# A change to a kernel

A Trainium2 kernel in raw Bass. Each change is traced through the code before it is run; then its result is given, and at the end why.

## The inputs

From the reference program:

~~~python
kernel_name = 'mk_lm_tower_d1_tok_ids1024_r4_47531c'
~~~

The reference program's inputs, by name, type and shape:

~~~text
x: int32 [32, 128]
L0_tok_weight: float32 [50257, 256]
L0_attn_q_proj: float32 [256, 256]
L0_attn_k_proj: float32 [256, 256]
L0_attn_v_proj: float32 [256, 256]
L0_attn_o_proj: float32 [256, 256]
L0_ffn_wg: float32 [256, 8]
L0_ffn_W1: float32 [8, 256, 1024]
L0_ffn_b1: float32 [8, 1024]
L0_ffn_W2: float32 [8, 1024, 256]
L0_ffn_b2: float32 [8, 256]
~~~

## The kernel

This version passes the check below. Parts that the changes do not touch are left out, as marked.

~~~python
from contextlib import ExitStack
import concourse.bass as bass
from concourse import mybir
P = 128
F32 = mybir.dt.float32
F32R = mybir.dt.float32r
BF16 = mybir.dt.bfloat16
U32 = mybir.dt.uint32
I32 = mybir.dt.int32
ALU = mybir.AluOpType
ACT = mybir.ActivationFunctionType
AX_X = mybir.AxisListType.X
EPS = 1e-5
Q_MASK = tuple(2.0 ** e for e in (116, 90, 64, 38, 12))
# ... lines 15 to 21 stand in the diff
        self.n, self.off, self.period = n, off, period
        self.slot = off % period
    def times(self, per, more=0):
        base = per * self.off + more
        return base if isinstance(self.n, int) else self.n * (per * self.period) + base
# ... lines 27 to 29 left out
    def back(self, k):
        return Turn(self.n, self.off - k, self.period)
def wait(engine, semaphore, value):
    if isinstance(value, int) and value <= 0:
        return
    engine.wait_ge(semaphore, value)
def hold(engine, semaphore, value):
    wait(engine, semaphore, value)
    if not isinstance(value, int):
        engine.nop(nofuse=True)
def lm_block(nc, x, table, wq, wk, wv, wo, wg, W1, b1, W2, b2, out):
    NB, S = x.shape
    D = table.shape[1]
    E, _, F = W1.shape
    H, DK = 16, D // 16
    N = NB * S
    CAP = int(N / E * 1.25) + 1
    KC = D // P
    GB = 2
    NG = NB // GB
    GT = GB * S
    QUADS = H // 4
    PARTS = 3
    KS_ROWS = 6 * DK
    SCALE = float(DK) ** -0.5
    NT = 6
    TS = -(-CAP // NT)
    TS += TS % 2
    SL = NT * TS
    NH = SL // 2
    FC = F // P
    NOWHERE = 1 << 20
    assert S == P and TS <= P and NH <= 512 and KC * F == FC * D
    slots = nc.dram_tensor("rows_of_slots", [E * SL, ROW], F32)
# ... lines 64 to 66 left out
    with ExitStack() as whole:
        def sb_in(scope):
            return lambda name, shape, dt: scope.enter_context(nc.sbuf_tensor(name, shape, dt))
        sb = sb_in(whole)
        def sem(name):
            return whole.enter_context(nc.semaphore(name))
        bank = {n: whole.enter_context(nc.psum_tensor(n, [P, 512], F32))
                for n in ("S0", "S1", "C0", "C1", "PV", "M0", "M1", "M2")}
        bS = [bank["S0"], bank["S1"]]
        bC = [bank["C0"], bank["C1"]]
        bPV, bM0, bM1, bM2 = bank["PV"], bank["M0"], bank["M1"], bank["M2"]
# ... lines 78 to 81 left out
        halfneg = sb("halfneg", [P, 8], F32)
# ... lines 83 to 116 left out
def attention_phase(nc, sb_in, sem, v):
    x, table, wq, wk, wv, wo, wg, b1, b2 = (v[n] for n in ("x", "table", "wq", "wk", "wv", "wo", "wg", "b1", "b2"))
    NB, S, D, E, H, DK, CAP, KC, GB, NG, GT, QUADS = (
        v[n] for n in ("NB", "S", "D", "E", "H", "DK", "CAP", "KC", "GB", "NG", "GT", "QUADS"))
    PARTS, KS_ROWS, SCALE, SL, FC, NOWHERE, N = (
        v[n] for n in ("PARTS", "KS_ROWS", "SCALE", "SL", "FC", "NOWHERE", "N"))
    slots, qparts, kparts, outf = (v[n] for n in ("slots", "qparts", "kparts", "outf"))
    bS, bC, bPV, bM0, bM1, bM2 = (v[n] for n in ("bS", "bC", "bPV", "bM0", "bM1", "bM2"))
    identf, biases, halfneg, raw, load_half = (
# ... lines 126 to 129 left out
    MASKS = 8
    Q_PAIRS = ((0, 0), (1, 2), (0, 1))
    K_PAIRS = ((1, 2), (0, 0), (0, 1))
    with ExitStack() as scope:
        sb = sb_in(scope)
        h = sb("h", [P, NB, ROW], F32)
        pos = [sb(f"pos{i}", [P, GB], U32) for i in range(2)]
        trib, constb = v["trib"], v["constb"]
# ... lines 138 to 157 stand in the diff
        rs1 = sb("rs1", [P, GB], F32)
        xn = sb("xn", [P, GB, D], F32)
        xth = sb("xth", [P, KC, GT], F32R)
        xtl = sb("xtl", [P, KC, GT], F32R)
# ... lines 162 to 167 left out
        va = [sb(f"va{i}", [P, GB, H, 2 * DK], F32) for i in range(RING)]
        mx = [sb(f"mx{i}", [P, H, GB], F32) for i in range(RING)]
        nm = [sb(f"nm{i}", [GB * H, S], BF16) for i in range(RING)]
        pt = [sb(f"pt{i}", [P, 4, S], F32) for i in range(4)]
        osb = [sb(f"os{i}", [P, QUADS, S], F32) for i in range(GB)]
        rec = sb("rec", [P, GB, H], F32)
        on = sb("on", [P, GB, D], F32)
        oth = sb("oth", [P, KC, GT], F32R)
# ... lines 176 to 185 stand in the diff
        oh = sb("oh", [P, GB, E], BF16)
        dl = sb("dl", [P, GB, E], F32)
        ex = sb("ex", [P, GB, E], F32)
        se = sb("se", [P, GB], F32)
# ... lines 190 to 193 left out
        d_x, d_w, d_c, d_init, v_ones = (sem(n) for n in ("d_x", "d_w", "d_c", "d_init", "v_ones"))
        d_g = [sem(f"d_g{i}") for i in range(RING)]
        d_qw, d_kw = sem("d_qw"), sem("d_kw")
        d_q = [sem(f"d_q{i}") for i in range(RING)]
        d_k = [sem(f"d_k{i}") for i in range(RING)]
        d_sh = [sem(f"d_sh{i}") for i in range(RING)]
        d_rows, d_slot, v_pos = v["d_rows"], v["d_slot"], v["v_pos"]
        g_set, g_cst, v_cst = sem("g_set"), sem("g_cst"), sem("v_cst")
        p_qmask, p_kmask, a_mask = sem("p_qmask"), sem("p_kmask"), sem("a_mask")
# ... lines 203 to 220 stand in the diff
            return Turn(n, off, RING)
        LAST = NG + AHEAD
# ... lines 223 to 242 stand in the diff
        def sync(sp):
            sp.dma_start(xi[:, :], x).then_inc(d_x, 16)
            for m, w in enumerate((wq, wk, wv, wo)):
                sp.dma_start(wraw[:, m], w.rearrange("(c p) d -> p c d", p=P)).then_inc(d_w, 16)
            sp.dma_start(wgs[:, :, :], wg.rearrange("(k p) e -> p k e", p=P)).then_inc(d_c, 16)
            sp.dma_start(bias_raw[0:E * FC, :], b1.rearrange("e (c p) -> (e c) p", p=P)).then_inc(d_c, 16)
            sp.dma_start(bias_raw[E * FC:, :], b2.rearrange("e (c p) -> (e c) p", p=P)).then_inc(d_c, 16)
            def stacks(parts, stacked, pairs, done):
                for r, (first, second) in enumerate(pairs):
# ... lines 252 to 254 left out
                    sp.dma_start(stacked[r:KS_ROWS:3, :, :], rows_of).then_inc(done, 16)
            def fixed_rows(i):
                for stack, rows_of, more in ((ks[i], kmask8, 1), (qs[i], qmask8, 2)):
                    sp.wait_ge(a_mask, more)
                    sp.dma_start(stack[KS_ROWS:, :, :].rearrange("p h t -> p (h t)").rearrange(
                                     "p (a c) -> p a c", c=MASKS * S),
                                 rows_of.unsqueeze(1).to_broadcast([P - KS_ROWS, H * GT // S // MASKS, MASKS * S])
                                 ).then_inc(d_fixed[i], 16)
            fixed_rows(0)
            fixed_rows(1)
            def step(n, i):
                g = group(n, i)
                if g:
                    hold(sp, pe_C, g.back(RING - 1).times(UNITS))
                    if g.off >= RING:
                        sp.dma_start(qs[g.slot][KS_ROWS:KS_ROWS + 1, :, :], qmask[0:H * GT // P, :]).then_inc(d_zero[g.slot], 16)
# ... lines 271 to 287 left out
                        sp.dma_start(slots[:, :].rearrange("(p a m) c -> p a (m c)", p=96, a=BLANKS)[:, c], blank
                                     ).then_inc(d_init, 16)
                if i == BLANKS + 1:
                    sp.wait_ge(d_init, 16 * BLANKS)
# ... lines 292 to 298 stand in the diff
                                 h[:, bass.ds(g.times(GB), GB), 0:D]).then_inc(d_rows, 16)
            steps(sp, step)
        def gpsimd(pool):
            pool.memset(identf[:, :], 0.0).then_inc(g_cst, 1)
# ... lines 303 to 307 left out
            pool.affine_select(out=trib[:, :], in_=trib[:, :], compare_op=ALU.is_ge, fill=0.0, base=0,
                               pattern=[[1, P]], channel_multiplier=-1).then_inc(g_set, 1)
            pool.iota(eps_of[:, :], pattern=[[0, GB], [1, E]], base=0, channel_multiplier=0).then_inc(g_set, 1)
            pool.iota(h[:, :, D + 3].bitcast(U32), pattern=[[P, NB]], base=0, channel_multiplier=1).then_inc(g_set, 1)
# ... lines 312 to 324 stand in the diff
                    pool.indirect_dma_start(out=h[:, b, 0:D], out_offset=None, in_=table,
                                            in_offset=bass.IndirectOffsetOnAxis(ap=idt[:, b:b + 1], axis=0)
                                            ).then_inc(d_g[g % RING], 16)
            def mask_rows():
                per, at = len(Q_MASK), KS_ROWS + 1
# ... lines 330 to 337 left out
                pool.affine_select(out=kmask[:, :], in_=kmask[:, :], compare_op=ALU.is_ge, fill=1.0, base=-at,
                                   pattern=[[0, S]], channel_multiplier=1).then_inc(p_kmask, 1)
# ... lines 340 to 347 left out
                                   ).then_inc(p_qmask, 1)
            gathers = list(range(NG))
            pool.wait_ge(v_idt, 1)
            for g in gathers[:2]:
# ... lines 352 to 359 stand in the diff
            del gathers[:1]
            def step(n, i):
                for s in range(UNITS):
                    g, u = shift_unit(n, i, s, C_LAG)
                    if g:
                        buf = pt[u % 4]
                        hold(pool, a_exp, g.times(UNITS, u + 1))
                        pool.affine_select(out=buf[:, :, :], in_=buf[:, :, :], compare_op=ALU.is_ge, fill=0.0,
                                           base=0, pattern=[[0, 4], [1, S]], channel_multiplier=-1
                                           ).then_inc(p_sel, 1)
                    g = group(n, i)
                    if g and s == 2:
                        wait(pool, a_q2, g.times(1, 1))
                        pool.tensor_tensor(qp[:, 2], qr[:, :, :], qp[:, 1], ALU.subtract).then_inc(p_q3, 1)
                    if g and s == 3:
                        wait(pool, a_k2, g.times(1, 1))
# ... lines 376 to 398 stand in the diff
            steps(pool, step)
        def scalar(act):
            for m in range(4):
                act.wait_ge(pe_w, m + 1)
# ... lines 403 to 408 stand in the diff
                    act.activation(dst.rearrange("p (a t) -> p a t", t=S),
                                   src[KS_ROWS:, :].unsqueeze(1).to_broadcast([P - KS_ROWS, MASKS, S]), ACT.Copy
                                   ).then_inc(a_mask, 1)
            def step(n, i):
                def scores(s):
                    g, u = shift_unit(n, i, s, C_LAG)
                    if g:
                        wait(act, pe_C, g.times(UNITS, u + 1))
                        wait(act, pe_PV, g.times(UNITS, u - 3))
                        act.activation(pt[u % 4][:, :, :], bC[u % 2][:, :].rearrange("p (j t) -> p j t", j=4),
                                       ACT.Exp, scale=SCALE).then_inc(a_exp, 1)
                def values(g, b):
                    if g:
                        wait(act, pe_PV, g.times(UNITS, 4 * b + 4))
                        act.activation(osb[b][:, :, :], bPV[:, :].rearrange("p (a t) -> p a t", a=QUADS),
                                       ACT.Copy).then_inc(a_os, 1)
# ... lines 425 to 429 left out
                def second_part(g, rest_done, parts, rest, second_done):
                    wait(act, rest_done, g.times(1, 1))
                    act.activation(parts[:, 1], rest[:, :, :], ACT.Copy).then_inc(second_done, 1)
                def from_bank(dst, src, done, g, signal):
# ... lines 434 to 462 stand in the diff
                scores(2)
                if g0:
                    second_part(g0, v_qr, qp, qr, a_q2)
                if g0:
# ... lines 467 to 473 left out
                if g2:
                    wait(act, pe_mT, g2.times(1, 1))
                    act.activation(nm[g2.slot][:, :], bM2[0:GB * H, 0:S], ACT.Copy, scale=-1.0).then_inc(a_nm, 1)
                    hold(act, a_nm, g2.times(1, 1))
                    hold(act, pe_C, g2.back(RING - 1).times(UNITS))
                    act.dma_start(qs[g2.slot][KS_ROWS:KS_ROWS + 1, :, :].rearrange("p h (b t) -> p (h b) t", b=GB),
# ... lines 480 to 501 stand in the diff
                for k in range(KC):
                    for b in range(GB):
                        at = (k * GB + b) * P
                        last = pe.transpose(dst[:, at:at + P], src[:, b, k * P:(k + 1) * P], identf[:, :])
                return last
# ... lines 507 to 513 left out
            pe.transpose(bM0[:, 0:NB], xf[:, :], identf[0:NB, 0:NB]).then_inc(pe_id, 1)
# ... lines 515 to 517 left out
            for m in range(4):
                dst = [bM1, bM2, bS[0], bS[1]][m]
                for k in range(KC):
                    for c in range(KC):
                        last = pe.transpose(dst[:, k * D + c * P:k * D + (c + 1) * P],
                                            wraw[:, m, c, k * P:(k + 1) * P], identf[:, :])
                last.then_inc(pe_w, 1)
# ... lines 525 to 539 stand in the diff
                pairs = [(a, b) for k in range(KC) for a, b in ((0, 0), (0, 1), (1, 0))]
                for m, (a, b) in enumerate(pairs):
                    k = m // 3
                    last = pe.matmul(dst, lhs[a](k), rhs[b](k), start=(m == 0), stop=(m == len(pairs) - 1))
                return last
# ... lines 545 to 550 left out
            def turn_values(dst, g, b):
                wait(pe, a_os, g.times(GB, b + 1))
                for a in range(QUADS):
                    last = pe.transpose(dst[:, a * P:(a + 1) * P], osb[b][:, a, :], identf[:, :])
                last.then_inc(pe_OT, 1)
            def step(n, i):
                for s in range(UNITS):
                    idle_work(bPV if i < NG else bS[0], FILL.get((i, s), 0))
                    g, u = shift_unit(n, i, s, S_LAG)
                    if g:
                        if u == 0:
                            wait(pe, d_q[g.slot], g.round(48, 48))
                            wait(pe, d_k[g.slot], g.round(48, 48))
                            wait(pe, d_fixed[g.slot], 32)
                            wait(pe, d_zero[g.slot], g.round(16))
                        dst, b = bS[u % 2], u // QUADS
                        wait(pe, v_mx, g.times(UNITS, u - 1))
# ... lines 568 to 572 left out
                        last.then_inc(pe_S, 1)
                    g, u = shift_unit(n, i, s, C_LAG)
                    if g:
# ... lines 576 to 578 left out
                        wait(pe, a_exp, g.times(UNITS, u - 1))
                        for j in range(4):
                            hh = (u % QUADS) * 4 + j
                            last = pe.matmul(bC[u % 2][:, j * S:(j + 1) * S],
                                             ks[g.slot][0:KS_ROWS + 1, hh, b * S:(b + 1) * S],
                                             qs[g.slot][0:KS_ROWS + 1, hh, b * S:(b + 1) * S], start=True, stop=True)
# ... lines 585 to 591 stand in the diff
                        wait(pe, v_on, g.times(GB, GB))
                        turn4(bM1, on).then_inc(pe_oT, 1)
# ... lines 594 to 606 stand in the diff
                    g = group(n, i + 1)
                    if g and s == 7:
                        if g.off == 1:
# ... lines 610 to 612 left out
                        wait(pe, v_on, g.back(4).times(GB, 1))
                        turn4(bM0, xn).then_inc(pe_T, 1)
                    g = group(n, i - 2)
                    if g and s == 4:
# ... lines 617 to 655 stand in the diff
                        pe.matmul(bM2[:, 2 * E:3 * E], onesb[:, :], oh[:, 0, :], start=True, stop=False)
                        pe.matmul(bM2[:, 2 * E:3 * E], onesb[:, :], oh[:, 1, :], start=False, stop=True
                                  ).then_inc(pe_rk, 1)
                    g = group(n, i)
                    if g and s == 1:
                        wait(pe, a_xth, g.times(1, 1))
                        wait(pe, v_xtl, g.times(1, 1))
                        project(bM0, 0).then_inc(pe_Q, 1)
                    g = group(n, i - 3)
                    if g and s == 6:
                        wait(pe, a_q1, g.times(1, 4) if group(n, i) else NG)
                        wait(pe, v_qr, g.times(1, 4) if group(n, i) else NG)
# ... lines 668 to 670 left out
                    if g:
                        b = u // QUADS
                        if u == 0:
                            wait(pe, a_V, g.times(1, 1))
                        if u % QUADS == 0:
                            wait(pe, a_os, g.times(GB, b))
                        wait(pe, p_sel, g.times(UNITS, u + 1))
                        for j in range(4):
                            hh = (u % QUADS) * 4 + j
                            last = pe.matmul(bPV[32 * j:32 * j + 32, (u % QUADS) * S:(u % QUADS + 1) * S],
                                             va[g.slot][:, b, hh, :], pt[u % 4][:, j, :], start=True, stop=True)
                        last.then_inc(pe_PV, 1)
            steps(pe, step)
            idle_work(bS[0], 44)
# ... lines 685 to 692 stand in the diff
            for i in range(RING):
                last = dve.memset(va[i][:, :, :, DK:2 * DK], 1.0)
            last.then_inc(v_cst, 1)
            dve.wait_ge(g_set, 4)
            dve.tensor_scalar(iota8[:, :, :], eps_of[:, :].rearrange("p (b e) -> p b e", b=GB), -float(E), None,
                              ALU.add).then_inc(v_cst, 1)
            dve.tensor_scalar(base[:, :], eps_of[:, 0:E], float(SL), -1.0, ALU.mult, ALU.add).then_inc(v_base, 1)
            dve.tensor_scalar(limit[:, :], eps_of[:, 0:E], float(SL), float(CAP - 1), ALU.mult, ALU.add
                              ).then_inc(v_cst, 1)
# ... lines 702 to 709 left out
            def stats(g, st, mean, var, ve, s_st, s_mv, s_ve):
# ... lines 711 to 718 left out
                dve.tensor_scalar(ve[:, :], var, EPS, None, ALU.add).then_inc(s_ve, 1)
            def normalise(g, dst, mean, rs, done):
                for b in range(GB):
                    last = dve.tensor_scalar(dst[:, b, :], h[:, GB * g.off + b, 0:D], mean(b), rs(b),
                                             ALU.subtract, ALU.mult)
                last.then_inc(done, 1)
# ... lines 725 to 730 stand in the diff
                normalise(g, xn, lambda b: mv1[:, b, 0:1], lambda b: rs1[:, b:b + 1], v_xn)
            g0 = group(0, 0)
# ... lines 733 to 743 stand in the diff
                    if g:
                        wait(dve, pe_S, g.times(UNITS, u + 1))
                        dve.tensor_reduce(mx[g.slot][:, 4 * (u % QUADS):4 * (u % QUADS) + 4, u // QUADS],
                                          bS[u % 2][:, :].rearrange("p (j t) -> p j t", j=4), AX_X, ALU.max
                                          ).then_inc(v_mx, 1)
                def low_part(g, dst, src, high, high_done, signal):
                    wait(dve, high_done, g.times(1, 1))
                    dve.tensor_tensor(dst[:, :, :], src[:, :].rearrange("p (k t) -> p k t", k=KC),
                                      high[:, :, :].bitcast(F32), ALU.subtract).then_inc(signal, 1)
                def rest_of(g, src, parts, rest, first_done, third_done, rest_done):
                    wait(dve, first_done, g.times(1, 1))
                    wait(dve, third_done, g.times(1))
                    dve.tensor_tensor(rest[:, :, :], src[:, :].rearrange("p (k t) -> p k t", k=KC), parts[:, 0],
                                      ALU.subtract).then_inc(rest_done, 1)
                def divide(g, b, bank):
                    src = bank[:, :].rearrange("p (h c) -> p h c", h=H)
                    wait(dve, pe_OT, g.times(GB, b + 1))
                    dve.reciprocal(rec[:, b, :], src[:, :, DK]).then_inc(v_rec, 1)
                    wait(dve, v_rec, g.times(GB, b + 1))
# ... lines 763 to 780 stand in the diff
                if g4:
                    divide(g4, 1, bM1)
                if g0:
# ... lines 784 to 787 left out
                maxima(4)
                if nxt and i > 1:
                    stats1(nxt)
# ... lines 791 to 799 stand in the diff
                if g3:
# ... lines 801 to 821 stand in the diff
                dve.tensor_reduce(first[:, :], leq[:, :, :], AX_X, ALU.min).then_inc(v_first, 1)
                wait(dve, v_first, g.times(1, 1))
                dve.tensor_tensor(oh[:, :, :], iota8[:, :, :], spread(first), ALU.is_equal).then_inc(v_oh, 1)
            def weigh(g):
                wait(dve, a_ex, g.times(1, 1))
                dve.tensor_reduce(se[:, :], ex[:, :, :], AX_X, ALU.add).then_inc(v_se, 1)
                wait(dve, v_se, g.times(1, 1))
                dve.reciprocal(h[:, bass.ds(g.times(GB), GB), D], se[:, :]).then_inc(v_w, 1)
            def place(g):
                wait(dve, pe_rk, g.times(1, 1))
                wait(dve, v_base, g.times(1, 1))
                rk = bM2[:, 0:GB * E].rearrange("p (b e) -> p b e", b=GB)
                dve.tensor_tensor(cn[:, :, :], rk, base[:, :].unsqueeze(1).to_broadcast([P, GB, E]), ALU.add
                                  ).then_inc(v_cn, 1)
                wait(dve, v_cn, g.times(1, 1))
                dve.tensor_tensor(base[:, :], bM2[:, GB * E:(GB + 1) * E], base[:, :], ALU.add).then_inc(v_base, 1)
                dve.tensor_tensor(over[:, :, :], cn[:, :, :], limit[:, :].unsqueeze(1).to_broadcast([P, GB, E]),
                                  ALU.is_gt).then_inc(v_over, 1)
                wait(dve, v_over, g.times(1, 1))
                dve.scalar_tensor_tensor(out=pl[:, :, :], in0=over[:, :, :], scalar=BIG, in1=cn[:, :, :],
                                         op0=ALU.mult, op1=ALU.add).then_inc(v_pl, 1)
                wait(dve, v_pl, g.times(1, 1))
                dve.tensor_tensor(pm[:, :, :], pl[:, :, :], oh[:, :, :], ALU.mult).then_inc(v_pm, 1)
                wait(dve, v_pm, g.times(1, 1))
                wait(dve, d_slot[g.slot % 2], 16 * GB * (g.off // 2))
                with nc.allow_low_precision(reason="slot numbers are whole and far below 2**24"):
                    dve.tensor_reduce(pos[g.slot % 2][:, :], pm[:, :, :], AX_X, ALU.add).then_inc(v_pos, 1)
            steps(dve, step)
        return {"sync": sync, "gpsimd": gpsimd, "scalar": scalar, "tensor": tensor, "vector": vector}
def expert_phase(nc, sb_in, sem, v):
    D, E, KC, F, FC, SL, NT, TS, NH, N = (v[n] for n in ("D", "E", "KC", "F", "FC", "SL", "NT", "TS", "NH", "N"))
    slots, outf, d_rows, d_slot, v_pos, NG = (v[n] for n in ("slots", "outf", "d_rows", "d_slot", "v_pos", "NG"))
    bS, bC, bPV, bM0, bM1, bM2 = (v[n] for n in ("bS", "bC", "bPV", "bM0", "bM1", "bM2"))
# ... lines 855 to 858 left out
    turn_bank = [bM0, bM1]
# ... lines 860 to 866 left out
    with ExitStack() as scope:
        sb = sb_in(scope)
# ... lines 869 to 871 left out
        xn = sb("xne", [TS, NT, D], F32)
        xh = [sb(f"xh{q}", [P, KC, SL], F32R) for q in range(2)]
        xl = [sb(f"xl{q}", [P, KC, SL], F32R) for q in range(2)]
        wh = [sb(f"weh{q}", [P, 2 * KC * F], F32R) for q in range(2)]
        wl = [sb(f"wel{q}", [P, 2 * KC * F], F32R) for q in range(2)]
# ... lines 877 to 883 left out
        a_xh, a_weh, a_gelu, a_hh, a_yt = (sem("a_" + n) for n in ("xh", "weh", "gelu", "hh", "yt"))
        v_exn, v_xl, v_wel, v_hl, v_ys = (sem("v_" + n) for n in ("exn", "xl", "wel", "hl", "ys"))
# ... lines 886 to 928 left out
        def scalar(act):
# ... lines 930 to 946 left out
            def step(n, i):
# ... lines 948 to 954 left out
                for u in range(NU):
                    wait(act, e_up, e.times(NU, u + 1))
                    hold(act, v_hl, e.times(NU, u - 3))
                    act.activation(gl[u % 4][:, :], up_bank[u % 4][:, 0:NH], ACT.Gelu,
                                   bias=biases[:, bass.ds(e.times(FC, u % FC), 1)]).then_inc(a_gelu, 1)
# ... lines 960 to 963 left out
                for v, count in enumerate((3, 2, 2, 1)):
# ... lines 965 to 970 left out
                    act.activation(yt[:, c, half * NH:(half + 1) * NH], down_bank[v % 2][:, 0:NH], ACT.Identity,
                                   bias=biases[:, bass.ds(e.times(KC, E * FC + c), 1)]).then_inc(a_yt, 1)
# ... lines 973 to 975 left out
        def tensor(pe):
            def turn(e, r):
                wait(pe, v_exn, e.times(NT, 2 * r + 2))
                wait(pe, v_xl, e.times(TURNS, r // 2))
                for k in range(KC):
                    for j in range(2):
                        at = (k * 2 + j) * TS
# ... lines 983 to 985 left out
            def back(e, j):
                wait(pe, a_yt, e.times(DOWN, KC * (1 + j // (NT // 2))))
                wait(pe, v_ys, e.times(NT, j - 1))
                if j < 2:
                    wait(pe, a_gelu, e.times(NU, NU))
                for c in range(KC):
                    last = pe.transpose(back_bank[j % 2][0:TS, c * P:(c + 1) * P], yt[:, c, j * TS:(j + 1) * TS],
                                        identf[:, :])
                last.then_inc(e_back, 1)
# ... lines 995 to 1044 left out
        def vector(dve):
# ... lines 1046 to 1058 left out
            def turned(e, r):
                wait(dve, a_xh, e.times(TURNS, r + 1))
                at = slice(2 * r * TS, 2 * (r + 1) * TS)
# ... lines 1062 to 1125 left out
~~~

## The check

Each version is built for the chip and then run in the instruction-level simulator with its race detector on. The run must end, and the outputs must be finite and agree with the reference within bounds. A version can fail by a data race, a semaphore race, a deadlock, NaN or inf, wrong values, a read of memory that it has not written, or a refusal by the build. The simulator fills memory that was never written with NaN and refuses most reads of bytes that still belong to an earlier tile. The race detector takes semaphore waits and drains, with what follows from them, as order. Queue order serves between TensorE's matmuls and transposes, except in the row-tile case below; on another engine it does not order a compute instruction's write after an earlier compute instruction's read, whatever the distance. It also counts as data races, when nothing orders them, two engines on one PSUM bank and 32-partition quadrant, reads included; two matmuls from different row tiles of one tiling mode into one bank and quadrant; and two Pool instructions in which different Q7 cores both read or both write the same 16 partitions, the cores being counted from each operand's start partition. A wait on an engine's compute instruction covers its earlier compute instructions. Most reads of SBUF or PSUM bytes last written under another tensor's name are refused, padding included.

## Change 1, to the kernel above

~~~diff
--- before.py
+++ after.py
@@ -15,7 +15,7 @@
 K_MASK = tuple(-(2.0 ** e) for e in (-93, -67, -41, -15, 11))
 RING = 4
 UNITS = 8
-AHEAD = 6
+AHEAD = 5
 ROW = 260
 class Turn:
     def __init__(self, n, off, period):
@@ -138,20 +138,25 @@
         onesb = sb("onesb", [P, P], BF16)
         qmask = sb("qmask", [P, S], BF16)
         kmask = sb("kmask", [P, S], BF16)
+        kmask8, qmask8 = (sb(f"{n}mask8", [P, MASKS * S], BF16)[KS_ROWS:, :] for n in "kq")
         eps_of = sb("eps_of", [P, GB * E], I32)
         iota8 = sb("iota8", [P, GB, E], F32)
         base = sb("base", [P, E], F32)
         limit = sb("limit", [P, E], F32)
         blank = raw[0][0:96, 0:SPREAD * ROW]
         wraw = raw[1][:, 0:4 * KC * D].rearrange("p (m c d) -> p m c d", m=4, c=KC)
-        wh = [sb(f"wh{m}", [P, KC, D], F32R) for m in range(4)]
-        wl = [sb(f"wl{m}", [P, KC, D], F32R) for m in range(4)]
+        wh = [sb(f"wh{m}", [P, KC, D + E * (m // 2)], F32R) for m in range(4)]
+        wl = [sb(f"wl{m}", [P, KC, D + E * (m // 2)], F32R) for m in range(4)]
         wgs = sb("wgs", [P, KC, E], F32)
+        wgc = sb("wgc", [P, KC, E], F32)
+        meanw = sb("meanw", [P, P], F32)
+        xg = sb("xg", [P, NB, E], F32)
+        std1 = sb("std1", [P, NB], F32)
+        lg = sb("lg", [P, GB, E], F32)
         bias_raw = sb("bias_raw", [E * (FC + KC), P], F32)
         xi = sb("xi", [NB, S], I32)
         xf = sb("xf", [NB, S], F32)
         idt = sb("idt", [P, NB], U32)
-        minus = sb("minus", [P, GB], F32)
         st1 = sb("st1", [P, GB, 6], F32)
         mv1 = sb("mv1", [P, GB, 2], F32)
         ve1 = sb("ve1", [P, GB], F32)
@@ -176,10 +181,6 @@
         otl = sb("otl", [P, KC, GT], F32R)
         st2 = sb("st2", [P, GB, 6], F32)
         ve2 = sb("ve2", [P, GB], F32)
-        mm2, mr2 = sb("mm2", [P, GB], F32), sb("mr2", [P, GB], F32)
-        xn2 = sb("xn2", [P, GB, D], F32)
-        x2t = sb("x2t", [P, KC, GT], F32)
-        kmask8, qmask8 = (t[KS_ROWS:, :, :].rearrange("p a b -> p (a b)").bitcast(BF16) for t in (x2t, xn2))
         lmax = sb("lmax", [P, GB], F32)
         leq = sb("leq", [P, GB, E], F32)
         first = sb("first", [P, GB], F32)
@@ -203,18 +204,17 @@
         d_zero, d_fixed = ([sem(f"{n}{i}") for i in range(RING)] for n in ("d_zero", "d_fixed"))
         v_xf, pe_id, v_idt, pe_w, a_wh, v_wl = (sem(n) for n in ("v_xf", "pe_id", "v_idt", "pe_w", "a_wh", "v_wl"))
         pe_bias, v_bias, v_blank = sem("pe_bias"), sem("v_bias"), sem("v_blank")
-        pe_T, pe_Q, pe_K, pe_V, pe_S, pe_mT, pe_C, pe_PV, pe_OT, pe_oT, pe_O, pe_x2T, pe_lg, pe_rk = (
-            sem("pe_" + n) for n in ("T", "Q", "K", "V", "S", "mT", "C", "PV", "OT", "oT", "O", "x2T", "lg", "rk"))
-        a_xn, a_xn2, a_xth, a_q1, a_q2, a_k1, a_k2, a_V, a_exp, a_nm, a_os, a_oth, a_x2t, a_ex = (
-            sem("a_" + n) for n in ("xn", "xn2", "xth", "q1", "q2", "k1", "k2", "V", "exp", "nm", "os", "oth", "x2t", "ex"))
+        pe_T, pe_Q, pe_K, pe_V, pe_S, pe_mT, pe_C, pe_PV, pe_OT, pe_oT, pe_O, pe_rk, pe_wg = (
+            sem("pe_" + n) for n in ("T", "Q", "K", "V", "S", "mT", "C", "PV", "OT", "oT", "O", "rk", "wg"))
+        a_xth, a_q1, a_q2, a_k1, a_k2, a_V, a_exp, a_nm, a_os, a_oth, a_wg, a_ex = (
+            sem("a_" + n) for n in ("xth", "q1", "q2", "k1", "k2", "V", "exp", "nm", "os", "oth", "wg", "ex"))
         v_st1, v_mv1, v_ve1, v_xn, v_xtl, v_qr, v_kr, v_mx, v_rec, v_on, v_otl = (
             sem("v_" + n) for n in ("st1", "mv1", "ve1", "xn", "xtl", "qr", "kr", "mx", "rec", "on", "otl"))
-        v_h1, v_st2, v_mv2, v_ve2, v_lmax, v_leq, v_first, v_dl, v_se, v_w = (
-            sem("v_" + n) for n in ("h1", "st2", "mv2", "ve2", "lmax", "leq", "first", "dl", "se", "w"))
+        v_h1, v_lg, v_wg, v_st2, v_mv2, v_ve2, v_lmax, v_leq, v_first, v_dl, v_se, v_w = (
+            sem("v_" + n) for n in ("h1", "lg", "wg", "st2", "mv2", "ve2", "lmax", "leq", "first", "dl", "se", "w"))
         v_oh, v_cn, v_over, v_pl, v_pm, v_base = (
             sem("v_" + n) for n in ("oh", "cn", "over", "pl", "pm", "base"))
-        p_q3, p_k3, p_sel, p_rs1, p_rs2, p_mm2, p_mr2 = (sem("p_" + n) for n in ("q3", "k3", "sel", "rs1", "rs2", "mm2", "mr2"))
-        v_minus = sem("v_minus")
+        p_q3, p_k3, p_sel, p_rs1, p_rs2, p_sd1 = (sem("p_" + n) for n in ("q3", "k3", "sel", "rs1", "rs2", "sd1"))
         def group(n, off):
             if isinstance(n, int) and not 0 <= off < NG:
                 return None
@@ -223,20 +223,18 @@
         def steps(eng, step):
             for i in range(LAST):
                 step(0, i)
-        def final(g):
-            return g.off == NG - 1
-        def turn_bank(g):
-            return bC[0] if final(g) else bM2
-        def logit_bank(g):
-            return bC[1] if final(g) else bM2
+        def value_bank(b):
+            return (bM1, bM2)[b]
         def shift_unit(n, i, s, lag):
             d, u = divmod(s - lag, UNITS)
             return group(n, i + d), u
         S_LAG, C_LAG, PV_LAG = UNITS + 4, 2 * UNITS + 7, 3 * UNITS + 1
+        def router_bank(at, count):
+            return bC[1][:, at * E:(at + count) * E].rearrange("p (k e) -> p k e", e=E)
         def weight_columns(w, m):
             bank = (bM1, bM2, bS[0], bS[1])[m]
             if m > 1:
-                return [(w[:, :, :], bank[:, :].rearrange("p (k d) -> p k d", k=KC))]
+                return [(w[:, :, 0:D], bank[:, :].rearrange("p (k d) -> p k d", k=KC))]
             return [(w[:, k, c * P:(c + 1) * P].rearrange("p (d j) -> p d j", d=DK),
                      bank[:, k * D:(k + 1) * D].rearrange("p (j c d) -> p c d j", c=KC, d=DK)[:, c])
                     for k in range(KC) for c in range(KC)]
@@ -292,7 +290,7 @@
                 if BLANKS < i <= BLANKS + 4 * KC:
                     e, quarter = divmod(i - BLANKS - 1, 2 * KC)
                     load_half[quarter // KC](sp, e, e, quarter % KC)
-                g = group(n, i - 6)
+                g = group(n, i - 5)
                 if g:
                     hold(sp, v_h1, g.times(1, 1))
                     sp.dma_start(outf[bass.ds(g.times(GT), GT), :].rearrange("(b p) c -> p b c", p=P),
@@ -312,13 +310,18 @@
             def store_slots(g, b):
                 if g.off == 0:
                     pool.wait_ge(d_init, 16 * BLANKS)
-                hold(pool, a_xn2, g.times(1, 1))
+                hold(pool, p_rs2, g.times(1, 1))
                 hold(pool, v_w, g.times(1, 1))
                 hold(pool, v_pos, g.times(1, 1))
                 pool.indirect_dma_start(out=slots[:, :],
                                         out_offset=bass.IndirectOffsetOnAxis(ap=pos[g.slot % 2][:, b:b + 1], axis=0),
                                         in_=h[:, GB * g.off + b, :], in_offset=None,
                                         bounds_check=E * SL - 1, oob_is_err=False).then_inc(d_slot[g.slot % 2], 16)
+            def factors(g):
+                wait(pool, v_ve1, g.times(1, 1))
+                pool.tensor_tensor(rs1[:, :], ve1[:, :], halfneg[:, 0:GB], ALU.pow).then_inc(p_rs1, 1)
+                wait(pool, p_rs1, g.times(1, 1))
+                pool.tensor_tensor(std1[:, GB * g.off:GB * (g.off + 1)], ve1[:, :], rs1[:, :], ALU.mult).then_inc(p_sd1, 1)
             def gather(g):
                 wait(pool, d_g[g % RING], 16 * GB * (g // RING))
                 for b in range(GB * g, GB * g + GB):
@@ -352,8 +355,7 @@
                 gather(g)
             del gathers[:2]
             pool.wait_ge(v_cst, 1)
-            pool.wait_ge(v_ve1, 1)
-            pool.tensor_tensor(rs1[:, :], ve1[:, :], halfneg[:, 0:GB], ALU.pow).then_inc(p_rs1, 1)
+            factors(group(0, 0))
             mask_rows()
             for g in gathers[:1]:
                 gather(g)
@@ -376,23 +378,16 @@
                         pool.tensor_tensor(kp[:, 2], kr[:, :, :], kp[:, 1], ALU.subtract).then_inc(p_k3, 1)
                     g = group(n, i + 1)
                     if g and s == (0 if i < 2 else 5):
-                        wait(pool, v_ve1, g.times(1, 1))
-                        pool.tensor_tensor(rs1[:, :], ve1[:, :], halfneg[:, 0:GB], ALU.pow).then_inc(p_rs1, 1)
+                        factors(g)
                     g = group(n, i - 4)
                     if g and s == 7:
                         wait(pool, v_ve2, g.times(1, 1))
-                        if g.off == 0:
-                            pool.wait_ge(v_minus, 1)
-                        pool.tensor_tensor(mm2[:, :], h[:, GB * g.off:GB * (g.off + 1), D + 1], minus[:, 0:GB], ALU.mult
-                                           ).then_inc(p_mm2, 1)
                         pool.tensor_tensor(h[:, GB * g.off:GB * (g.off + 1), D + 2], ve2[:, :], halfneg[:, 0:GB], ALU.pow
                                            ).then_inc(p_rs2, 1)
-                        wait(pool, p_rs2, g.times(1, 1))
-                        wait(pool, p_mm2, g.times(1, 1))
-                        pool.tensor_tensor(mr2[:, :], mm2[:, :], h[:, GB * g.off:GB * (g.off + 1), D + 2], ALU.mult
-                                           ).then_inc(p_mr2, 1)
-                    g = group(n, i - 6)
+                    g = group(n, i - (6 if i < NG + 4 else 5))
                     if g and s in (5, 7):
+                        if i == NG + 4:
+                            store_slots(g.back(1), s // 6)
                         store_slots(g, s // 6)
                     if isinstance(n, int) and gathers and s in (6, 7):
                         gather(gathers.pop(0))
@@ -403,6 +398,10 @@
                 for dst, src in weight_columns(wh[m], m):
                     last = act.activation(dst, src, ACT.Copy)
                 last.then_inc(a_wh, 1)
+            act.wait_ge(v_wg, 1)
+            act.activation(wh[2][:, :, D:], wgc[:, :, :], ACT.Copy).then_inc(a_wg, 1)
+            act.wait_ge(pe_wg, 2)
+            act.activation(wh[3][:, :, D:], router_bank(1, KC), ACT.Copy).then_inc(a_wg, 1)
             def spread_rows():
                 for dst, src, done in ((kmask8, kmask, p_kmask), (qmask8, qmask, p_qmask)):
                     act.wait_ge(done, len(Q_MASK) + 2)
@@ -434,29 +433,20 @@
                     wait(act, done, g.times(1, 1))
                     act.activation(dst[:, :, :], src[:, :].rearrange("p (k t) -> p k t", k=KC), ACT.Copy
                                    ).then_inc(signal, 1)
-                def second_norm(g):
-                    wait(act, p_mr2, g.times(1, 1))
-                    wait(act, pe_x2T, g.times(1))
-                    if g.off == 0:
-                        for ring in d_fixed:
-                            act.wait_ge(ring, 32)
-                    for b in range(GB):
-                        row = h[:, GB * g.off + b, :]
-                        last = act.activation(xn2[:, b, :], row[:, 0:D], ACT.Identity, bias=mr2[:, b:b + 1],
-                                              scale=row[:, D + 2:D + 3])
-                    last.then_inc(a_xn2, 1)
-                g0, g2, g3, g4, g5, g6 = (group(n, i - k) for k in (0, 2, 3, 4, 5, 6))
+                g0, g2, g3, g4, g5 = (group(n, i - k) for k in (0, 2, 3, 4, 5))
                 if g0:
                     from_bank(xth, bM0, pe_T, g0, a_xth)
                 if i == 0:
                     spread_rows()
                 scores(0)
-                if g6:
-                    wait(act, v_dl, g6.times(1, 1))
-                    act.activation(ex[:, :, :], dl[:, :, :], ACT.Exp).then_inc(a_ex, 1)
+                if g5:
+                    wait(act, v_dl, g5.times(1, 1))
+                    wait(act, p_rs2, g5.times(1, 1))
+                    for b in range(GB):
+                        last = act.activation(ex[:, b, :], dl[:, b, :], ACT.Exp,
+                                              scale=h[:, GB * g5.off + b, D + 2:D + 3])
+                    last.then_inc(a_ex, 1)
                 values(g4, 1)
-                if g5 and not final(g5):
-                    second_norm(g5)
                 scores(1)
                 if g0:
                     first_part(g0, pe_Q, bM0, qp, d_qw, a_q1)
@@ -480,22 +470,16 @@
                                   nm[g2.slot][:, :]).then_inc(d_sh[g2.slot], 16)
                 values(g3, 0)
                 scores(5)
-                if g5:
-                    if final(g5):
-                        wait(act, pe_lg, g5.times(1))
-                    if g5.off == 0:
-                        for ring in d_fixed:
-                            act.wait_ge(ring, 32)
-                    from_bank(x2t, turn_bank(g5), pe_x2T, g5, a_x2t)
                 scores(6)
                 scores(7)
-                if g4 and final(g4):
-                    second_norm(g4)
                 if g0:
                     wait(act, pe_V, g0.times(1, 1))
                     wait(act, pe_PV, g0.back(RING - 1).times(UNITS))
-                    act.activation(va[g0.slot][:, :, :, 0:DK].rearrange("p b h d -> p (b h) d"),
-                                   bM1[:, :].rearrange("p (c d) -> p c d", d=DK), ACT.Copy).then_inc(a_V, 1)
+                    for b in range(GB):
+                        act.activation(va[g0.slot][:, b, :, 0:DK],
+                                       value_bank(b)[:, 0:D].rearrange("p (h d) -> p h d", d=DK), ACT.Copy)
+                        last = act.activation(xg[:, GB * g0.off + b, :], value_bank(b)[:, D:D + E], ACT.Copy)
+                    last.then_inc(a_V, 1)
             steps(act, step)
         def tensor(pe):
             def turn4(dst, src):
@@ -525,15 +509,25 @@
             pe.wait_ge(d_c, 48)
             pe.transpose(bC[0][:, 0:E * (FC + KC)], bias_raw[:, :], identf[0:E * (FC + KC), 0:E * (FC + KC)]
                          ).then_inc(pe_bias, 1)
+            pe.wait_ge(v_cst, 2)
+            for c in range(KC):
+                last = pe.matmul(bC[1][:, 0:E], meanw[:, :], wgs[:, c, :], start=(c == 0), stop=(c == KC - 1))
+            last.then_inc(pe_wg, 1)
             pe.wait_ge(v_idt, 1)
             pe.wait_ge(v_xn, 1)
             turn4(bM0, xn).then_inc(pe_T, 1)
+            pe.wait_ge(v_wg, 1)
+            for k in range(KC):
+                for c in range(KC):
+                    last = pe.matmul(bC[1][:, (1 + k) * E:(2 + k) * E], wraw[:, 3, c, k * P:(k + 1) * P], wgc[:, c, :],
+                                     start=(c == 0), stop=(c == KC - 1))
+            last.then_inc(pe_wg, 1)
             idle_work(bPV, 7)
             pe.wait_ge(a_wh, 4)
             pe.wait_ge(v_wl, 4)
             pe.wait_ge(v_idt, 1)
             pe.wait_ge(v_bias, 1)
-            pe.wait_ge(v_cst, 4)
+            pe.wait_ge(v_cst, 5)
             pe.wait_ge(v_ones, 1)
             pe.wait_ge(g_set, 4)
             def passes(dst, lhs, rhs):
@@ -585,7 +579,7 @@
                         last.then_inc(pe_C, 1)
                     g = group(n, i - 4)
                     if g and s == 2:
-                        wait(pe, v_h1, g.times(1))
+                        wait(pe, v_lg, g.times(1))
                         wait(pe, a_V, g.times(1, 4) if group(n, i - 1) else NG)
                         turn_values(bM1, g, 1)
                     if g and s == 3:
@@ -594,13 +588,19 @@
                     g = group(n, i)
                     if g and s == 2:
                         wait(pe, a_nm, g.back(3).times(1, 1))
-                        wait(pe, v_base, g.back(6).times(1, 2))
+                        wait(pe, v_base, g.back(5).times(1, 2))
                         project(bM2, 1).then_inc(pe_K, 1)
                     if g and s == 7:
-                        wait(pe, v_h1, g.back(4).times(1, 1))
+                        wait(pe, v_lg, g.back(4).times(1, 1))
                         wait(pe, a_V, g.times(1))
+                        wait(pe, a_nm, g.back(2).times(1, 1))
+                        wait(pe, a_k1, g.times(1, 1))
+                        wait(pe, v_kr, g.times(1, 1))
+                        if g.off == 0:
+                            pe.wait_ge(a_wg, 2)
+                            pe.wait_ge(v_wg, 3)
                         for b in range(GB):
-                            last = passes(bM1[:, b * D:(b + 1) * D],
+                            last = passes(value_bank(b)[:, 0:D + E],
                                           [lambda k, t=t, b=b: t[:, k, b * S:(b + 1) * S] for t in (xth, xtl)],
                                           [lambda k, w=w: w[2][:, k, :] for w in (wh, wl)])
                         last.then_inc(pe_V, 1)
@@ -617,39 +617,23 @@
                         wait(pe, v_mx, g.times(UNITS, UNITS))
                         wait(pe, a_k1, g.times(1, 3) if group(n, i) else NG)
                         wait(pe, v_kr, g.times(1, 3) if group(n, i) else NG)
-                        wait(pe, v_base, g.back(4).times(1, 2))
+                        wait(pe, v_base, g.back(3).times(1, 2))
                         pe.transpose(bM2[0:GB * H, 0:S], mx[g.slot][:, :, :].rearrange("p h b -> p (h b)"), identf[:, :]).then_inc(pe_mT, 1)
                     g = group(n, i - 4)
                     if g and s == 5:
                         wait(pe, a_oth, g.times(1, 1))
                         wait(pe, v_otl, g.times(1, 1))
+                        wait(pe, a_nm, g.times(1, 3) if group(n, i - 2) else NG)
                         for b in range(GB):
-                            last = passes(bM1[:, b * D:(b + 1) * D],
+                            last = passes(value_bank(b)[:, 0:D + E],
                                           [lambda k, t=t, b=b: t[:, k, b * S:(b + 1) * S] for t in (oth, otl)],
                                           [lambda k, w=w: w[3][:, k, :] for w in (wh, wl)])
                         last.then_inc(pe_O, 1)
                     g = group(n, i - 5)
-                    if g and s == 5 and not final(g):
-                        wait(pe, a_xn2, g.times(1, 1))
-                        wait(pe, v_base, g.times(1, 1))
-                        wait(pe, a_nm, g.times(1, 4) if group(n, i - 2) else NG)
-                        turn4(bM2, xn2).then_inc(pe_x2T, 1)
-                    if g and s == 6:
-                        wait(pe, a_x2t, g.times(1, 1))
-                        for b in range(GB):
-                            for k in range(KC):
-                                last = pe.matmul(logit_bank(g)[:, b * E:(b + 1) * E], x2t[:, k, b * S:(b + 1) * S],
-                                                 wgs[:, k, :], start=(k == 0), stop=(k == KC - 1))
-                        last.then_inc(pe_lg, 1)
-                    g = group(n, i - 4)
-                    if g and s == 7 and final(g):
-                        wait(pe, a_xn2, g.times(1, 1))
-                        wait(pe, a_exp, UNITS * NG)
-                        turn4(turn_bank(g), xn2).then_inc(pe_x2T, 1)
-                    g = group(n, i - 6)
                     if g and s == 1:
                         wait(pe, v_oh, g.times(1, 1))
-                        wait(pe, v_dl, g.times(1, 1))
+                        wait(pe, a_V, g.times(1, 5) if group(n, i - 1) else NG)
+                        wait(pe, v_lg, g.times(1, 1))
                         pe.matmul(bM2[:, 0:E], trib[:, :], oh[:, 0, :], start=True, stop=True)
                         pe.matmul(bM2[:, E:2 * E], trib[:, :], oh[:, 1, :], start=True, stop=False)
                         pe.matmul(bM2[:, E:2 * E], onesb[:, :], oh[:, 0, :], start=False, stop=True)
@@ -685,8 +669,8 @@
         def vector(dve):
             dve.wait_ge(d_x, 16)
             dve.tensor_copy(xf[:, :], xi[:, :]).then_inc(v_xf, 1)
-            dve.memset(minus[:, :], -1.0).then_inc(v_minus, 1)
             dve.memset(halfneg[:, :], -0.5).then_inc(v_cst, 1)
+            dve.memset(meanw[:, :], 1.0 / D).then_inc(v_cst, 1)
             dve.memset(onesb[:, :], 1.0).then_inc(v_ones, 1)
             dve.wait_ge(pe_id, 1)
             dve.tensor_copy(idt[:, :], bM0[:, 0:NB]).then_inc(v_idt, 1)
@@ -725,6 +709,7 @@
             def stats1(g):
                 wait(dve, d_g[g.slot], g.round(16 * GB, 16 * GB))
                 hold(dve, v_xn, g.times(1))
+                wait(dve, p_sd1, g.times(1))
                 stats(g, st1, lambda b: mv1[:, b, :], mv1[:, :, 1], ve1, v_st1, v_mv1, v_ve1)
             def norm1(g):
                 wait(dve, p_rs1, g.times(1, 1))
@@ -733,11 +718,18 @@
             stats1(g0)
             low_weights(0)
             norm1(g0)
+            dve.wait_ge(pe_wg, 1)
+            dve.tensor_tensor(wgc[:, :, :], wgs[:, :, :], bC[1][:, 0:E].unsqueeze(1).to_broadcast([P, KC, E]),
+                              ALU.subtract).then_inc(v_wg, 1)
             for m in (1, 2, 3):
                 low_weights(m)
+            dve.wait_ge(a_wg, 2)
+            dve.tensor_tensor(wl[2][:, :, D:], wgc[:, :, :], wh[2][:, :, D:].bitcast(F32), ALU.subtract).then_inc(v_wg, 1)
+            dve.tensor_tensor(wl[3][:, :, D:], router_bank(1, KC), wh[3][:, :, D:].bitcast(F32), ALU.subtract
+                              ).then_inc(v_wg, 1)
             dve.wait_ge(pe_bias, 1)
             dve.tensor_copy(biases[:, :], bC[0][:, 0:E * (FC + KC)]).then_inc(v_bias, 1)
-            dve.wait_ge(v_cst, 4)
+            dve.wait_ge(v_cst, 5)
             def step(n, i):
                 def maxima(s):
                     g, u = shift_unit(n, i, s, S_LAG)
@@ -763,18 +755,18 @@
                     dve.tensor_tensor(on[:, b, :].rearrange("p (h d) -> p h d", h=H), src[:, :, 0:DK],
                                       rec[:, b, :].unsqueeze(2).to_broadcast([P, H, DK]), ALU.mult
                                       ).then_inc(v_on, 1)
-                g0, g3, g4, g5, g6, nxt = (group(n, i - k) for k in (0, 3, 4, 5, 6, -1))
+                g0, g3, g4, g5, nxt = (group(n, i - k) for k in (0, 3, 4, 5, -1))
                 if g0:
                     low_part(g0, xtl, bM0, xth, a_xth, v_xtl)
                 if i < 2:
                     stats1(nxt)
                     norm1(nxt)
                 maxima(0)
-                if g6:
-                    weigh(g6)
+                if g5:
+                    weigh(g5)
                 maxima(1)
-                if g6:
-                    place(g6)
+                if g5:
+                    place(g5)
                 if g0:
                     rest_of(g0, bM0, qp, qr, a_q1, p_q3, v_qr)
                 maxima(2)
@@ -791,9 +783,17 @@
                 maxima(5)
                 if g4:
                     wait(dve, pe_O, g4.times(1, 1))
-                    hg = h[:, bass.ds(g4.times(GB), GB), 0:D]
-                    dve.tensor_tensor(hg, bM1[:, :].rearrange("p (b d) -> p b d", b=GB), hg, ALU.add
-                                      ).then_inc(v_h1, 1)
+                    for b in range(GB):
+                        row = h[:, GB * g4.off + b, 0:D]
+                        last = dve.tensor_tensor(row, value_bank(b)[:, 0:D], row, ALU.add)
+                    last.then_inc(v_h1, 1)
+                    wait(dve, a_V, g4.times(1, 1))
+                    wait(dve, p_sd1, g4.times(1, 1))
+                    for b in range(GB):
+                        at = GB * g4.off + b
+                        last = dve.scalar_tensor_tensor(out=lg[:, b, :], in0=xg[:, at, :], scalar=std1[:, at:at + 1],
+                                                        in1=value_bank(b)[:, D:D + E], op0=ALU.mult, op1=ALU.add)
+                    last.then_inc(v_lg, 1)
                 if nxt and i > 1:
                     norm1(nxt)
                 maxima(6)
@@ -801,21 +801,20 @@
                     divide(g3, 0, bM0)
                 if g4:
                     wait(dve, v_h1, g4.times(1, 1))
-                    hold(dve, a_xn2, g4.times(1))
+                    wait(dve, p_rs2, g4.times(1))
                     b0 = GB * g4.off
                     stats(g4, st2, lambda b: h[:, b0 + b, D + 1:D + 3], h[:, b0:b0 + GB, D + 2], ve2, v_st2, v_mv2, v_ve2)
                 maxima(7)
-                if g5:
-                    route(g5)
+                if g4:
+                    route(g4)
             def spread(t):
                 return t[:, :].unsqueeze(2).to_broadcast([P, GB, E])
             def route(g):
-                lg = logit_bank(g)[:, 0:GB * E].rearrange("p (b e) -> p b e", b=GB)
-                wait(dve, pe_lg, g.times(1, 1))
-                dve.tensor_reduce(lmax[:, :], lg, AX_X, ALU.max).then_inc(v_lmax, 1)
+                wait(dve, v_lg, g.times(1, 1))
+                dve.tensor_reduce(lmax[:, :], lg[:, :, :], AX_X, ALU.max).then_inc(v_lmax, 1)
                 wait(dve, v_lmax, g.times(1, 1))
-                dve.tensor_tensor(leq[:, :, :], lg, spread(lmax), ALU.is_equal).then_inc(v_leq, 1)
-                dve.tensor_tensor(dl[:, :, :], lg, spread(lmax), ALU.subtract).then_inc(v_dl, 1)
+                dve.tensor_tensor(leq[:, :, :], lg[:, :, :], spread(lmax), ALU.is_equal).then_inc(v_leq, 1)
+                dve.tensor_tensor(dl[:, :, :], lg[:, :, :], spread(lmax), ALU.subtract).then_inc(v_dl, 1)
                 wait(dve, v_leq, g.times(2, 1))
                 dve.tensor_tensor(leq[:, :, :], leq[:, :, :], iota8[:, :, :], ALU.mult).then_inc(v_leq, 1)
                 wait(dve, v_leq, g.times(2, 2))
~~~

### Trace

1. The diff in order.
 - `AHEAD` 6→5, so `LAST = NG + 5`.
 - Own SBUF for `kmask8`/`qmask8`; `wh`/`wl` 2 and 3 gain E columns; new `wgc, meanw, xg, std1, lg`; `minus, mm2, mr2, xn2, x2t` go.
 - Semaphores: `pe_wg, a_wg, v_wg, v_lg, p_sd1` in; `pe_x2T, pe_lg, a_xn, a_xn2, a_x2t, p_mm2, p_mr2, v_minus` out.
 - `value_bank(b)` = bM1/bM2; `router_bank` in bC[1].
 - Sync stores `outf` at i-5.
 - Pool: `factors`; only the `rs2` pow is kept; slot stores are doubled at i == NG+4.
 - Scalar: router columns, scaled exp, V split over two banks with `xg`.
 - Tensor: router products, V and O of D+E columns, new waits, rk at i-5.
 - Vector: `wgc`, router low parts, `lg`, and weigh/place/route one step earlier.

2. Constants. ROW=260 with column D+3 in use gives D=256, KC=2. `if g.off >= RING` shows groups beyond 4. Does the shorter loop cut off sync's `BLANKS < i <= BLANKS + 4 * KC`? That needs BLANKS+8 <= NG+4. The line setting BLANKS is left out; NG is 32 // 2 = 16, so only a BLANKS above 12 could bite.

3. Algebra. `wgc` is wg less its column mean (`meanw`=1/D over both c). `wh[3][:,:,D:]` takes sum over c of wraw[:,3,c,k].T @ wgc, which is Wo^T·wgc, the right side because wh holds W transposed. `xg`=xn·wgc; `std1`=ve1·ve1^-0.5=sqrt(ve1), so xg·std1 = x·wgc. lg then lacks only rs2, which is positive: the argmax stands, and `scale=h[..D+2]` restores it in Exp. The three-pass hi/lo products replace an fp32 matmul, leaving a small rounding risk on near ties.

4. Startup cycle? PE: transposes, bias, v_cst>=2 (halfneg, meanw), pe_wg=1, v_xn, turn4, v_wg>=1, pe_wg=2. Vector: low_weights(0), norm1(g0), pe_wg>=1, v_wg=1, low_weights 1..3, a_wg>=2. Scalar: four a_wh, v_wg>=1, a_wg=1, pe_wg>=2, a_wg=2. Pool's `factors` needs only v_ve1. Every wait points backward. v_cst totals 5: halfneg, meanw, va, iota8, limit; both waits say 5.

5. bC[1] conflicts? PE's second write waits v_wg 1 (Vector's read); Scalar reads after pe_wg 2; Vector after a_wg 2. The first score product there lies at lag 23, i=2, after PE waits `v_wg, 3` in V of group 0. Closed.

6. `wraw` is raw[1], now read later by PE. Can sync reload raw[1] too soon? sync runs `fixed_rows(0)` first, waiting a_mask, which Scalar raises only after `act.wait_ge(pe_wg, 2)`. That covers the read.

7. bM2 in PE order of step i: rk(i-5) s1, K(i) s2, mT(i-2) s4, O b=1(i-4) s5, V b=1(i) s7.
 - rk waits a_V to i (g+5) for V(i-1), v_lg for O(i-5); mT(i-3) was closed by O's a_nm wait one step earlier.
 - K waits v_base (i-5)+2, the place reads, and a_nm i-2. For i=1..3 no printed K wait names V(i-1). Does it race? Q at s1 waits `a_xth` i+1, and Scalar issues that copy after V's copies; a wait on an engine's compute instruction covers its earlier compute instructions. Ordered.
 - mT waits a_k1, v_kr to i+1 and v_base i-3.
 - O waits a_nm i-1. At i >= NG+2 there is no mT: is place(i-5) still ahead? O follows turn4(bM1,on), which waits v_on, raised by `divide(g4, 1, bM1)` after `place(g5)` on Vector. Ordered.
 - V waits v_lg i-3 (O(i-4)), a_nm i-1, a_k1 and v_kr i+1.

8. bM1: turn_values waits v_lg of group i-5 and a_V; oT waits v_on; O waits a_oth, v_otl; V waits v_lg. The Trainium skill warns that two engines on one bank and quadrant collide, reads included; each handover here has a semaphore.

9. Cycles in steady state. K at s2 waits place(i-5), which needs weigh, a_ex (Scalar after scores(0)), and p_rs2 from Pool at step i-1, s=7, fed by stats(g4) before maxima(7). rk's v_oh comes from route at the end of Vector's step i-1, needing only pe_S of that step. V at s7 needs lg, after pe_O at s5 and maxima(5). O's a_nm needs Scalar up to its nm copy, fed by mT at s4. All resolve.

10. Small buffers. `lg` overwritten while route(g-1) reads it? The dl subtract precedes leq's second write, and Vector waits `v_leq, g.times(2, 2)`, covering it. `dl`: weigh(g-1) waits a_ex before route(g). `ex`: v_dl(g) follows weigh(g-1). `ve1`: stats1 waits p_sd1 of the earlier group; rs1 is rewritten only after v_ve1, itself after v_xn and p_sd1. `ve2`: p_rs2. `oh`: place(g-1) waited pe_rk and v_pm. `xg`: a_V; `std1`: p_sd1.

11. Slot stores. At i=NG+3 group NG-3 is stored, at NG+4 groups NG-2 and NG-1, each b once. place(g) at step g+5 waits the stores of g-2, issued at step g+4; counts 16·GB·(off//2) agree. The row's mean, rs2 and weight are held by p_rs2 and v_w; outf stores cover i=5..NG+4.

12. lg and wgc each have one PSUM input; V/O write 256+E fp32 columns, at most 512 for any E up to 256; Pool touches SBUF only. The Trainium skill's one-bank rule holds. The masks' 4 KiB replace xn2 and x2t's 4 KiB; the rest grows little, and the total cannot be formed.

13. No fault is found on the printed lines. The riskiest access is K(i) over V(i-1) in bM2, closed by Q's `wait(pe, a_xth, g.times(1, 1))`. What remains is rounding of the routing and the unseen BLANKS. The forecast is a pass.

Verdict before the run: it passes the check (chance of passing: 81 in 100).

### Result

The version passed the check.

## Why change 1 passed

A near version failed with a data race:

~~~text
PsumBankConflict: PSUM bank conflict (core 0): Activation READ(M2) and the earlier PE WRITE(M2) both use PSUM bank 7, partitions 0-31, and nothing orders them: the earlier instruction is PE instruction #80 and engine Activation is only synchronized with PE instructions through #68.
Prior Instruction I-3487 :  PE Matmult out=[dt.float32@M2_set:[[512, 128], [1, 264]]] in=[dt.float32r@wh2_set+264:[[528, 128], [1, 264]], dt.float32r@xtl_set+384:[[512, 128], [1, 128]]] start_tensor_calc=False stop_tensor_calc=True tile_size=(128, 128) tile_position=(0, 0)  update:S[pe_V]++1
[cut]
~~~

From that version to this one:

~~~diff
--- before.py
+++ after.py
@@ -595,4 +595,6 @@
                         wait(pe, a_V, g.times(1))
                         wait(pe, a_nm, g.back(2).times(1, 1))
+                        wait(pe, a_k1, g.times(1, 1))
+                        wait(pe, v_kr, g.times(1, 1))
                         if g.off == 0:
                             pe.wait_ge(a_wg, 2)
~~~

The easiest place to break is bM2. The change moves the second half of V there: `value_bank(b)` returns bM2 for b=1, and PE writes 264 columns into it at s == 7. In the same step PE had put K into bM2 at s == 2. From i=2 on, `mT` at s == 4 comes between them and already waits for `a_k1` and `v_kr` of the current group. In steps 0 and 1 there is no `mT`, and `a_nm` at `g.back(2).times(1, 1)` is a wait for -1 or 0, which `wait` skips. In step 0 only two waits prove that K's readers on Scalar and Vector have finished: `wait(pe, a_k1, g.times(1, 1))` and `wait(pe, v_kr, g.times(1, 1))`.

The near version differs by exactly these two lines. Its message names bank 7, M2, and PE instruction I-3487: 264 columns from `wh2_set`, with `update:S[pe_V]++1`, which is the b=1 V product. The Activation read is likely the first-part copy of K; the message does not print it. Activation's own waits reach only PE #68, and PE did not wait for the read before its write #80. V is 12 matmuls, six for each b, so #68 is the instruction before V's first; that fits group 0, where K is the product before V. The rule comes from the message and the check's PSUM-bank clause; the Trainium skill agrees that engines on one bank and quadrant collide, reads included. A V write that came first would also destroy unread K data; not run on a chip.

The trace in hindsight. The forecast was right. Step 7 decided it: "V waits v_lg i-3 (O(i-4)), a_nm i-1, a_k1 and v_kr i+1" has in its last two waits the ordering that the near version lacks. Step 13, though, ranked K over V(i-1) as the riskiest access, whereas the near run broke at V over K's readers.

Step 5 is false where it says "The first score product there lies at lag 23, i=2": lag 23 is u=0, which goes to bC[0]; bC[1] takes u=1, at 8i+s=24, so i=3, s=0. The conclusion stands, since V of group 0 is still earlier. Step 9 is false where it says that `v_oh` needs "only pe_S of that step": `route(g4)` waits for `v_lg`, which needs `pe_O` of the same step, and Vector also passes its `pe_OT` waits first. All of these come from PE's earlier step, so no cycle arises.

Step 2 rested on the left-out BLANKS, and step 12 on a space total that could not be formed. The pass settles both for this build and input, along with step 3's rounding doubt.

To carry over. When a matmul output moves to a PSUM bank that already serves another product in the same step, list that product's readers on each engine and check that PE waits for every one before the new write; a wait that covers them only through an older group's work is empty in the first steps.
